# A change to a kernel

A Trainium2 kernel in raw Bass. Each change is traced through the code before it is run; then its result is given, and at the end why.

## The inputs

The reference program's inputs, by name, type and shape:

~~~text
L0_attn_x: float32 [4, 1024, 256]
L0_attn_w_attn: float32 [256, 768]
L0_attn_w_proj: float32 [256, 256]
L0_ffn_wqkv: float32 [2, 256, 1536]
L0_ffn_q_scale: float32 [2, 64]
L0_ffn_k_scale: float32 [2, 64]
L0_ffn_wo: float32 [2, 512, 256]
L0_ffn_ln_g: float32 [2, 256]
L0_ffn_ln_b: float32 [2, 256]
L0_ffn_w1: float32 [2, 256, 1364]
L0_ffn_b1: float32 [2, 1364]
L0_ffn_w2: float32 [2, 682, 256]
L0_ffn_b2: float32 [2, 256]
L1_attn_Wq: float32 [256, 256]
L1_attn_bq: float32 [256]
L1_attn_Wk: float32 [256, 256]
L1_attn_bk: float32 [256]
L1_attn_Wv: float32 [256, 256]
L1_attn_bv: float32 [256]
L1_attn_Wu: float32 [256, 256]
L1_attn_bu: float32 [256]
L1_attn_Wo: float32 [256, 256]
L1_attn_bo: float32 [256]
L1_attn_ln_w: float32 [256]
L1_attn_ln_b: float32 [256]
L1_ffn_W1: float32 [1024, 256]
L1_ffn_b1: float32 [1024]
L1_ffn_W2: float32 [256, 1024]
L1_ffn_b2: float32 [256]
~~~

## The kernel

This version passes the check below. Parts that the changes do not touch are left out, as marked.

~~~python
from contextlib import ExitStack
import numpy as np
import concourse.bass as bass
from concourse import mybir
F32 = mybir.dt.float32
F32R = mybir.dt.float32r
BF16 = mybir.dt.bfloat16
ALU = mybir.AluOpType
ACT = mybir.ActivationFunctionType
AX = mybir.AxisListType
P = 128
B, N, D = 4, 1024, 256
TB = N // P
NT = B * TB
KD = D // P
DEPTH = 2
NRUN = 2 * DEPTH
# ... lines 18 to 21 left out
CH = -(-HID // P)
HTAIL = HID - (CH - 1) * P
TAILG = 64
U = 4
NIT = NT // U
GRP = NIT
# ... lines 28 to 39 left out
OFF = 16
# ... lines 41 to 76 left out
def build(nc, a, out):
    ctx = ExitStack()
    with ctx:
        scope = [ctx]
        def sb(name, shape, dt=F32):
            return scope[-1].enter_context(nc.sbuf_tensor(name, shape, dt))
# ... lines 83 to 122 left out
        s_prepA, s_prepB, s_prepV, s_prepP = sem("prepA"), sem("prepB"), sem("prepV"), sem("prepP")
# ... lines 124 to 135 left out
        V = [sb(f"V{i}", [P, INNER]) for i in range(U)]
# ... lines 137 to 155 left out
        hid = [sb(f"hid{i}", [P, 512]) for i in range(2)]
        hidh, hidl = sb("hid_hi", [P, CH - 1, 512], F32R), sb("hid_lo", [P, CH - 1, 512], F32R)
        hidt = sb("hid_tail", [P, 512], F32R)
        thr = sb("thr", [P, 8])
        tern = sb("tern", [P, 512])
        ones = sb("ones", [P, P])
        tern2 = tern[:, KD * P:].rearrange("p (k f) -> p k f", k=KD)
        W2raw = raw2[:, 0:KD * FF].rearrange("p (k f) -> p k f", k=KD)
        raw_r, raw2_r = tern1_r, tern2_r[:, :].rearrange("p (k f) -> p k f", k=KD)
        tw1 = raw_r[:, 0:CF * D].rearrange("p (c k f) -> p c k f", c=CF, k=KD)
        scope.pop().close()
# ... lines 167 to 173 stand in the diff
        qT_0, kT_0 = sb("linqT0", [P, 4, P]), sb("linkT0", [P, 4, P])
        sb("first_layer_rest", [P, 512])
        h0_0 = sb("h0T_hi0", [P, D], F32R), sb("h0T_lo0", [P, D], F32R)
        h0h, h0l = [h0_0[0], h0_1[0]], [h0_0[1], h0_1[1]]
        ysb, y0 = sb("ysum", [P, 512]), sb("y0", [P, D])
        yTh, yTl = sb("yT0_hi", [P, D], F32R), sb("yT0_lo", [P, D], F32R)
# ... lines 180 to 186 stand in the diff
        va.append(sb("v_one3", [P, H0, 32]))
        Sc = [sb(f"state{i}", [P, P]) for i in range(4)]
        wp_h, wp_l = sb("wproj_hi", [P, KD, D], F32R), sb("wproj_lo", [P, KD, D], F32R)
        sb("hidden_rest", [P, 3080])
        Xn0 = [sb(f"lnx{i}", [P, D]) for i in range(2)]
        st0, mv0, rv0, nm0, nmy = sb("st0", [P, 2, 6]), sb("mv0", [P, 2, 2]), sb("rv0", [P, 2]), sb("nm0", [P, 2]), sb("nmy", [P, 2])
        scope.pop().close()
        scope.append(ExitStack())
        wg_h, wg_l = sb("wgate_hi", [P, 5 * KD * D], F32R), sb("wgate_lo", [P, 5 * KD * D], F32R)
        wgate2 = sb("wgate_o", [P, KD * D])
        sb("kept_bias_rows", [P, 2 * D])
# ... lines 198 to 237 left out
        s_dvHL, s_peW2, s_dvYB, s_peHF, s_sHB, s_mdvY = sem("s_dvHL"), sem("s_peW2"), sem("s_dvYB"), sem("s_peHF"), sem("s_sHB"), sem("s_mdvY")
# ... lines 239 to 251 left out
        everything = [s_prepV, *s_x, s_raw, s_lndvST, s_lndvAG, s_lnplRV, s_lndvXN, s_lnsST, s_prepA, s_prepB, s_small, s_raw2,
# ... lines 253 to 256 left out
                      s_dvGH, s_peG, s_peA, s_acU, s_dvHD, s_xxHH, s_acHH, s_dvHL, s_peW2, s_dvYB, s_peHF, s_sHB, s_mdvY,
# ... lines 258 to 266 left out
        def tensor_program(e):
# ... lines 268 to 275 left out
            def three(o, lh, ll, rh, rl, start, stop):
                e.matmul(o, lh, rh, start=start, stop=False)
                e.matmul(o, lh, rl, start=False, stop=False)
# ... lines 279 to 291 left out
            def prep_A():
                need.update(prep)
# ... lines 294 to 296 left out
            def pass_A(run, ffn_first):
# ... lines 298 to 419 left out
                def slot(T, u):
                    if inside(T - 1):
                        pt_(T - 1, (u - 1) % U, 1)
                    if inside(T - 1):
                        pt_(T - 1, (u - 1) % U, 0)
                    if inside(T):
                        sc_(T, u, 0)
                    if inside(T + 2):
                        qk_(T + 2, (u + 2) % U, 0)
                    if inside(T + 1):
                        tr_(T + 1, (u + 1) % U, 1)
                    if inside(T - 1):
                        pt_(T - 1, (u - 1) % U, 3)
                    if inside(T - 1):
                        pt_(T - 1, (u - 1) % U, 2)
                    if inside(T):
                        sc_(T, u, 1)
                    if inside(T + 3):
                        qk_(T + 3, (u + 3) % U, 1)
                    if inside(T + 2):
                        v_(T + 2, (u + 2) % U)
                    if inside(T - 1):
                        pv_(T - 1, (u - 1) % U, 0)
                    if inside(T - 1):
                        pv_(T - 1, (u - 1) % U, 1)
                    if inside(T - 2):
                        wo_(T - 2, (u - 2) % U)
                    if inside(T + 1):
                        tr_(T + 1, (u + 1) % U, 0)
                    if inside(T + 4):
                        ht(T + 4, (u + 4) % U)
# ... lines 451 to 457 left out
                e.wait_ge(s_prepB, need['B'] + (2 if run else 4) + OFF)
                slot(-2, U - 2)
                e.wait_ge(s_prepB, need['B'] + 5 + OFF)
                if run:
                    e.wait_ge(s_dvYB, U * GRP * run + OFF)
# ... lines 463 to 484 left out
            def loads_F():
# ... lines 486 to 488 left out
                cnt.update(prep)
# ... lines 490 to 494 left out
            def ffn(pas, cb, l0, final=False, next_loads=None, more=False, follow=None):
# ... lines 496 to 538 left out
                def w2_(n, c, par):
# ... lines 540 to 542 left out
                    last = c == nch - 1
                    if l0 and c == 0 and isinstance(n, int) and n == 0:
                        e.wait_ge(s_prepV, need['V'] + OFF)
                        e.wait_ge(s_prepB, need['B'] + OFF)
                        e.wait_ge(s_dvY, NT * (pas + 1) + OFF)
                    if joined and c == 0 and isinstance(n, int) and n == 0:
                        e.wait_ge(s_prepV, cnt['V'] + 5 + OFF)
                        e.wait_ge(s_prepB, cnt['B'] + 2 + OFF)
                    for u in range(U):
# ... lines 552 to 556 left out
                        if opens:
                            e.wait_ge(s_dvYB, U * (G - (1 if l0 or joined and isinstance(n, int) and n == 0 else 2)) + u + 2 + OFF)
                        if not l0:
# ... lines 560 to 562 left out
                            i = e.matmul(o, hidl[:, c % RING, lt], raw2_r[:, :, c * P:(c + 1) * P], start=False, stop=last, skip_group_check=True)
                        elif last:
# ... lines 565 to 570 left out
                        if last:
                            i.then_inc(s_peW2, 1)
                    if not last:
                        i.then_inc(s_peHF, 1)
                def thresholds():
                    e.wait_ge(s_prepA, cnt['A'] + 2 + OFF)
                    e.wait_ge(s_prepB, cnt['B'] + 1 + OFF)
                    e.matmul(bank[5][:, 0:2], ones[:, :], thr[:, 0:2], start=True, stop=True).then_inc(s_prepP, 1)
                def turn(j, o):
                    e.wait_ge(s_prepB, cnt['B'] + 2 * j + 4 + OFF)
# ... lines 581 to 583 left out
                def group(n, par, pending=None, c0=0, c1=nch):
                    first = isinstance(n, int) and n == 0
                    final_ = isinstance(n, int) and n == GRP - 1
                    for c in range(c0, c1):
# ... lines 588 to 601 left out
                        elif final_ and follow:
                            follow(c)
# ... lines 604 to 609 left out
                def rest(pending=None, c0=0):
                    if l0:
# ... lines 612 to 614 left out
                        need.update(prep)
                        next_loads()
# ... lines 617 to 619 left out
                    for c in range(nch - LAG, nch - 1 if ternary else nch):
                        if follow and not ternary:
                            follow(c + LAG)
                        w2_(GRP - 1, c, 1)
                        if joined and c == nch - 2:
                            gate_begin()
                    if ternary:
                        last_w2.append(lambda: w2_(GRP - 1, CH - 1, 1))
                    elif pas > NRUN:
                        e.wait_ge(s_dvYB, U * (G0 + GRP) + OFF)
                if pas > NRUN:
                    return first, lambda c: group(0, 0, None, c, c + 1), lambda: rest(None, EARLY)
                return first, rest
            def loads_lin():
                prep['raw'] += 32
            def linear_attention():
                def ht(T, u):
                    r = u % 2
                    e.wait_ge(z_acXN, T + 1 + OFF)
                    e.wait_ge(z_acV, T + OFF)
                    for k in range(KD):
                        i = e.transpose(bank[1][:, k * P:(k + 1) * P], Xn0[r][:, k * P:(k + 1) * P], identf)
                    i.then_inc(z_peTR, 1)
                def proj(o, th, tl, wh, wl, c0, n):
                    for k in range(KD):
                        lt, c = (slice(k * P, (k + 1) * P), slice(c0, c0 + n))
                        i = three(o, th[:, lt], tl[:, lt], wh[:, k, c], wl[:, k, c], k == 0, k == KD - 1)
                    return i
                def q_(T, u):
                    r = u % 2
# ... lines 650 to 659 left out
                def tr_(T, u, j):
                    r = u % 2
                    e.wait_ge(z_dvQK, T + 1 + OFF)
                    if j == 1:
                        e.wait_ge(z_dvHT, (min(NT, T + 2) if isinstance(T, int) else T + 2) + OFF)
                    x = qkp[r][:, j, :, :].rearrange('p h d -> p (h d)')
                    for c in range(4):
                        i = e.transpose(bank[j][:, c * P:(c + 1) * P], x[:, c * P:(c + 1) * P], identf)
                    i.then_inc((z_peTQ, z_peTK)[j], 1)
                def sc_(T, u):
                    r = u % 2
# ... lines 671 to 676 stand in the diff
                            i = e.matmul(bank[4 + g][:, c * P:(c + 1) * P], kT0[r][rg, c, :], qT0[r][rg, c, :], start=True, stop=True)
                    i.then_inc(z_peAT, 1)
                def delta(T, u):
                    r = u % 2
                    e.wait_ge(z_acV, T + 1 + OFF)
                    e.wait_ge(z_dvQK, T + 1 + OFF)
                    e.wait_ge(z_acSC, T + OFF)
                    for c in range(4):
                        for g in range(4):
                            o = bank[2][32 * g:32 * g + 32, 32 * c:32 * c + 32]
                            i = e.matmul(o, qkp[r][:, 1, 4 * c + g, :], va[u % 4][:, 4 * c + g, :], start=u == 0 and c == 0, stop=True, skip_group_check=True)
# ... lines 688 to 703 left out
                            i = e.matmul(o, va[u % 4][:, 4 * c + g, :], at[r][g][:, c, :], start=u == 0 and c == 0, stop=True, skip_group_check=True)
                    i.then_inc(z_peNU, 1)
                def yb_(T, u):
                    e.wait_ge(z_acCY, T + 1 + OFF)
                    for c in range(4):
                        i = e.transpose(bank[3][:, c * P:(c + 1) * P], ysb[:, c * P:(c + 1) * P], identf)
                    i.then_inc(z_peYB, 1)
                def ty(T, u):
                    e.wait_ge(z_dvY, T + 1 + OFF)
                    for k in range(KD):
                        i = e.transpose(bank[3][:, k * P:(k + 1) * P], y0[:, k * P:(k + 1) * P], identf)
# ... lines 715 to 720 stand in the diff
                        q_(T + 1, (u + 1) % TB)
                    if inside(T - 2):
                        ty(T - 2, (u - 2) % TB)
                    if inside(T + 1):
                        v_(T + 1, (u + 1) % TB)
                        k_(T + 1, (u + 1) % TB)
                    if inside(T - 2):
                        pr(T - 2, (u - 2) % TB)
                    if inside(T + 2):
                        ht(T + 2, (u + 2) % TB)
                    if inside(T):
                        sc_(T, u)
                    if inside(T - 1):
                        num(T - 1, (u - 1) % TB)
                    if inside(T):
                        delta(T, u)
                    if inside(T + 1):
                        tr_(T + 1, (u + 1) % TB, 0)
                    if inside(T - 1):
                        yb_(T - 1, (u - 1) % TB)
                    if inside(T + 1):
                        tr_(T + 1, (u + 1) % TB, 1)
                def sequence(b):
                    for u in range(TB):
                        slot(TB * b + u, u)
                def begin(c):
                    if c == 3:
                        ht(0, 0)
                    if c == 4:
                        e.wait_ge(s_prepA, prep['A'] + 1 + OFF)
                        e.wait_ge(s_prepV, prep['V'] + 1 + OFF)
                        q_(0, 0)
                        k_(0, 0)
                    if c == CH:
                        v_(0, 0)
                    if c == CH + 1:
                        ht(1, 1)
                        e.wait_ge(s_prepB, prep['B'] + 1 + OFF)
                        tr_(0, 0, 0)
                def slots():
                    prep['A'] += 2
# ... lines 762 to 770 stand in the diff
                    for T in range(NT, NT + 2):
                        slot(T, T % TB)
                    e.wait_ge(z_acYN, NT + OFF)
                return slots, begin
            def loads_gate():
                prep['raw'] += 32
                for dst, name in ((wqg, 'L1_attn_Wq'), (wug, 'L1_attn_Wu'), (wog, 'L1_attn_Wo')):
                    prep['raw'] += 16
                for dst, name in ((bkv[:, 0:D], 'bk'), (bkv[:, D:2 * D], 'bv'), (burow, 'bu'), (lnw, 'ln_w'), (lnb, 'ln_b'), (borow, 'bo')):
                    prep['raw2'] += 16
                prep['small'] += 16
            def gated_attention():
# ... lines 783 to 827 left out
                def u_(T):
                    e.wait_ge(g_dvU, T + OFF)
                    if T == 0:
                        e.wait_ge(s_dvYB, U * GRP * (NRUN + 1) + OFF)
# ... lines 832 to 857 left out
                def begin():
                    tr(1)
                    kv(0)
                def slot(T):
                    if is_tile(T + 1) and T:
                        tr(T + 1)
                    if is_tile(T - LAG1):
                        out_(T - LAG1)
                    if is_tile(T) and T:
                        kv(T)
                    if is_tile(T - LAG1 - 2):
                        y_(T - LAG1 - 2)
                    if is_tile(T):
                        u_(T)
                    if is_tile(T - 1):
                        kk(T - 1)
                    if T % 2 == 0 and 4 <= T < NT + 4:
                        q(T // U - 1, T % U // 2)
                    if is_tile(T - LAG1 - 3):
                        pr(T - LAG1 - 3)
                return slot, begin
            loads_A(0)
            first_rest = ffn(NRUN, CH * GRP * NRUN, False)
# ... lines 881 to 883 left out
            linear_slots, linear_begin = linear_attention()
            for c in range(2):
                for l in range(DEPTH):
                    run = DEPTH * c + l
                    more = l + 1 < DEPTH
                    following = (lambda: loads_A(l + 1)) if more else loads_lin if c == 0 else loads_F
# ... lines 890 to 893 left out
                    first, rest = ffn(run, CH * GRP * run, True, next_loads=following, more=more, follow=first_turn if run == NRUN - 1 else None if more else linear_begin)
                    pass_A(run, first)
                    rest()
                if c == 0:
                    linear_slots()
            loads_gate()
            gate_slot, gate_begin = gated_attention()
            first, early, rest = ffn(NRUN + 1, CH * GRP * NRUN + CF * GRP, False, True)
# ... lines 902 to 909 left out
        def scalar_program(e):
# ... lines 911 to 932 left out
            def prep_A():
# ... lines 934 to 938 left out
                need.update(prep)
# ... lines 940 to 1047 left out
            def w1_begin():
                e.wait_ge(s_raw, prep['raw'] + OFF)
                prep['V'] += 2
                need.update(prep)
# ... lines 1052 to 1068 left out
            def loads_F():
# ... lines 1070 to 1072 left out
                cnt.update(prep)
# ... lines 1074 to 1077 left out
            def ffn(pas, cb, l0, final=False, next_loads=None, more=False, follow=None):
# ... lines 1079 to 1126 left out
                def group(n, par, c0=0, c1=nch):
                    first = isinstance(n, int) and n == 0
                    final_ = isinstance(n, int) and n == GRP - 1
                    for c in range(c0, c1):
# ... lines 1131 to 1144 left out
                        if follow and final_:
                            follow(c)
# ... lines 1147 to 1160 left out
                def rest(c0=0):
# ... lines 1162 to 1164 left out
                    if pas > NRUN:
                        e.wait_ge(s_dvYB, U * (G0 + GRP) + OFF)
# ... lines 1167 to 1174 left out
                if l0:
                    prep_w2(pas)
                    next_loads()
# ... lines 1178 to 1180 left out
            def linear_attention():
# ... lines 1182 to 1196 left out
                def rl(T, u):
                    e.wait_ge(z_peQK, T + 1 + OFF)
                    e.activation(mn[:, :], bank[0][:, :], ACT.Relu, scale=-1.0).then_inc(z_acRL, 1)
                def ex_(T, u):
                    e.wait_ge(z_acRL, T + 1 + OFF)
                    e.wait_ge(z_dvQK, T + OFF)
                    e.activation(ex[:, :], mn[:, :], ACT.Exp, scale=-1.0).then_inc(z_acEX, 1)
# ... lines 1204 to 1219 left out
                def slot(T, u):
                    if inside(T - 2):
                        ty(T - 2, (u - 2) % TB)
                    if inside(T + 1):
                        v_(T + 1, (u + 1) % TB)
                        rl(T + 1, (u + 1) % TB)
                        ex_(T + 1, (u + 1) % TB)
                    if inside(T + 2):
                        ht(T + 2, (u + 2) % TB)
                    if inside(T + 3):
                        xn(T + 3, (u + 3) % TB)
                    if inside(T - 3):
                        yn(T - 3, (u - 3) % TB)
                    if inside(T - 1):
                        num(T - 1, (u - 1) % TB)
                    if inside(T + 1):
                        tr_(T + 1, (u + 1) % TB, 0)
                        tr_(T + 1, (u + 1) % TB, 1)
                    if inside(T):
                        state(T, u)
                def sequence(b):
                    for u in range(TB):
                        slot(TB * b + u, u)
                def begin(c):
                    if c == 1:
                        e.wait_ge(s_raw, prep['raw'] + OFF)
                        e.activation(flat(wa_h[:, :, :]), flat(wa), ACT.Copy).then_inc(s_prepA, 1)
                    if c == 2:
                        xn(0, 0)
# ... lines 1249 to 1256 stand in the diff
                    xn(2, 2)
                    tr_(0, 0, 0)
                    e.wait_ge(s_peW2, U * GRP * DEPTH + OFF)
                    e.activation(flat(wp_h[:, :, :]), flat(wp), ACT.Copy).then_inc(s_prepA, 1)
                    tr_(0, 0, 1)
                    prep['A'] += 2
                    prep['B'] += 10
                    prep['V'] += 2
                    loads_A(0)
                    for b in range(B):
                        sequence(b)
                    for T in range(NT, NT + 3):
                        slot(T, T % TB)
                    e.wait_ge(z_acYN, NT + OFF)
                return slots, begin
# ... lines 1272 to 1314 left out
                def slot(T):
                    if is_tile(T + 1):
                        hi(T + 1)
                    if is_tile(T + 2):
                        xn(T + 2)
                    if T % 2 == 1 and 5 <= T < NT + 4:
                        q(T // U - 1, T % U // 2)
                    if is_tile(T - LAG1 - 2):
                        y_(T - LAG1 - 2)
                    if is_tile(T):
                        k_(T)
                    if is_tile(T - LAG1):
                        o_(T - LAG1)
                return slot
            loads_A(0)
            linear_slots, linear_begin = linear_attention()
            for c in range(2):
                for l in range(DEPTH):
                    run = DEPTH * c + l
                    more = l + 1 < DEPTH
                    following = (lambda: loads_A(l + 1)) if more else loads_lin if c == 0 else loads_F
# ... lines 1336 to 1340 left out
                    ffn(run, CH * GRP * run, True, next_loads=following, more=more, follow=linear_begin if run == DEPTH - 1 else None)
                if c == 0:
                    linear_slots()
            loads_gate()
            gate_slot = gated_attention()
            ffn(NRUN, CH * GRP * NRUN, False)
            first, early, rest = ffn(NRUN + 1, CH * GRP * NRUN + CF * GRP, False, True)
# ... lines 1348 to 1354 left out
        def vector_program(e):
# ... lines 1356 to 1410 left out
            def prep_A():
                need.update(prep)
# ... lines 1413 to 1435 left out
            def pass_A(run, finish, ffn_norm, ffn_first):
# ... lines 1437 to 1504 left out
                def extra(it, u):
                    last = isinstance(it, int) and it == NIT - 1
                    if last and u == U - 1:
# ... lines 1508 to 1512 left out
                def slot(T, u):
                    if inside(T - 1):
                        rs_(T - 1, (u - 1) % U, 0)
                    if inside(T + 2):
                        qk_(T + 2, (u + 2) % U, 1)
                    if inside(T + 2):
                        sum_(T + 2, (u + 2) % U, 1)
                    if inside(T - 3):
                        wo_(T - 3, (u - 3) % U)
                    if inside(T + 1):
                        norm_(T + 1, (u + 1) % U, 1)
                    if inside(T - 1):
                        rs_(T - 1, (u - 1) % U, 1)
                    if inside(T + 3):
                        ht(T + 3, (u + 3) % U)
                    if inside(T):
                        sc_(T, u, 1)
                    if inside(T):
                        sc_(T, u, 0)
                    if inside(T + 2):
                        sum_(T + 2, (u + 2) % U, 0)
                    if inside(T + 2):
                        qk_(T + 2, (u + 2) % U, 0)
                    if inside(T - 2):
                        ot_(T - 2, (u - 2) % U)
                    if inside(T):
                        sc_(T, u, 3)
                    if inside(T):
                        sc_(T, u, 2)
# ... lines 1542 to 1548 left out
                e.wait_ge(s_prepB, need['B'] + (0 if run else 3) + OFF)
# ... lines 1550 to 1607 left out
            def loads_F():
# ... lines 1609 to 1611 left out
                cnt.update(prep)
# ... lines 1613 to 1616 left out
            def ffn(pas, cb, l0, final=False, next_loads=None, more=False, follow=None):
# ... lines 1618 to 1681 left out
                def w2_(n, par, u0, u1):
                    G = G0 + n
                    acc = (bank[6], bank[7]) if l0 or par == 0 else (bank[3], bank[5])
                    for u in range(u0, u1):
# ... lines 1686 to 1688 left out
                        if l0:
                            e.tensor_tensor(v, o, v, ALU.add).then_inc(s_dvYB, 1)
                        else:
                            e.scalar_tensor_tensor(v, o, 0.5, v, ALU.mult, ALU.add).then_inc(s_dvYB, 1)
# ... lines 1693 to 1705 left out
                def gated_group(n, par):
                    first = isinstance(n, int) and n == 0
                    more = not (isinstance(n, int) and n == GRP - 1)
                    for c in range(CH):
# ... lines 1710 to 1712 left out
                        if c == 0 and more:
# ... lines 1714 to 1716 left out
                        if c == 2 and more:
                            norm_rows(n + 1)
                        if c == 3 and more:
                            tr(n + 1, 1 - par)
                        if follow and not more:
                            follow(c)
                    if ternary and first:
                        bias_rows()
                def relu_group(n, par, pending=None, c0=0, c1=CF):
                    first = isinstance(n, int) and n == 0
                    more = not (isinstance(n, int) and n == GRP - 1)
                    for c in range(c0, c1):
                        relu_piece(n, c)
                        if pas == NRUN and not more:
# ... lines 1731 to 1742 left out
                        if c == 0 and more:
                            ffn_stats(pas, l0, n + 1, 0, 2)
                        if c == 1 and more:
                            ffn_stats(pas, l0, n + 1, 2, U)
                        if c == 3 and more:
                            norm_rows(n + 1)
                        if c == 5 and more:
# ... lines 1750 to 1759 left out
                def rest(pending=None, c0=0):
                    if l0:
                        prep_w2()
                        e.wait_ge(s_prepB, prep['B'] + OFF)
                        next_loads()
# ... lines 1765 to 1772 left out
                def finish():
                    w2_(GRP - 1, 1, 0, U)
                    e.wait_ge(s_dvYB, U * (G0 + GRP) + OFF)
# ... lines 1776 to 1782 left out
            def linear_attention():
# ... lines 1784 to 1800 left out
                def feat(T, u):
# ... lines 1802 to 1806 left out
                    e.scalar_tensor_tensor(qkp[r][:, :, :, 0:D0].rearrange('p a h d -> p (a h) d'), bank[0][:, :].rearrange('p (x d) -> p x d', d=D0), 0.0, ex[:, :].rearrange('p (x d) -> p x d', d=D0), ALU.max, ALU.add).then_inc(z_dvQK, 1)
# ... lines 1808 to 1841 left out
                def slot(T, u):
                    if inside(T - 2):
                        ty(T - 2, (u - 2) % TB)
                    if inside(T + 3):
                        st_(T + 3, (u + 3) % TB)
                        ag_(T + 3, (u + 3) % TB)
                    if inside(T - 2):
                        pr(T - 2, (u - 2) % TB)
                        ys_(T - 2, (u - 2) % TB)
                    if inside(T + 1):
                        feat(T + 1, (u + 1) % TB)
                    if inside(T + 2):
                        ht(T + 2, (u + 2) % TB)
                    if inside(T - 2):
                        ya_(T - 2, (u - 2) % TB)
                    if inside(T):
                        at_(T, u, 0)
                        at_(T, u, 1)
                        at_(T, u, 2)
                    if inside(T - 1):
                        dn_(T - 1, (u - 1) % TB)
                        rc_(T - 1, (u - 1) % TB)
                        y_(T - 1, (u - 1) % TB)
                    if inside(T):
                        at_(T, u, 3)
                def sequence(b):
                    for u in range(TB):
                        slot(TB * b + u, u)
                def begin(c):
                    if c == 0:
                        for T in range(2):
                            st_(T, T)
                            ag_(T, T)
# ... lines 1875 to 1881 stand in the diff
                    ag_(2, 2)
                    feat(0, 0)
                    ht(1, 1)
                    finish()
                    e.wait_ge(s_prepA, prep['A'] + 2 + OFF)
                    e.tensor_tensor(flat(wp_l[:, :, :]), flat(wp), flat(wp_h[:, :, :]).bitcast(F32), ALU.subtract).then_inc(s_prepV, 1)
                    prep['A'] += 2
                    prep['B'] += 10
                    prep['V'] += 2
                    loads_A(0)
                    for b in range(B):
                        sequence(b)
                    for T in range(NT, NT + 2):
                        slot(T, T % TB)
                    e.wait_ge(z_acYN, NT + OFF)
                return slots, begin
# ... lines 1898 to 1971 left out
                def slot(T):
                    if T == -2:
                        stats1(0)
                    if is_tile(T + 1):
                        lo(T + 1)
                    if is_tile(T - LAG1 - 4):
                        pr(T - LAG1 - 4)
                    if is_tile(T - LAG1):
                        stats2(T - LAG1)
                    if is_tile(T - LAG1 - 1):
                        y_(T - LAG1 - 1)
                    if is_tile(T):
                        kv(T)
                    if is_tile(T):
                        u_(T)
                    if is_tile(T - LAG1 - 2):
                        y_low(T - LAG1 - 2)
                    if T % U == 0 and is_tile(T + U):
                        stats1(T // U + 1)
                    if T % TB == 0 and T >= TB and T <= NT:
                        clamp(T // TB - 1)
                return slot
            loads_A(0)
            first_norm = ffn(NRUN, CH * GRP * NRUN, False)
# ... lines 1996 to 2002 left out
            linear_slots, linear_begin = linear_attention()
            for c in range(2):
                for l in range(DEPTH):
                    run = DEPTH * c + l
                    more = l + 1 < DEPTH
                    following = (lambda: loads_A(l + 1)) if more else loads_lin if c == 0 else loads_F
# ... lines 2009 to 2018 left out
                    norm, first, rest, next_finish = ffn(run, CH * GRP * run, True, next_loads=following, more=more, follow=first_steps if run == NRUN - 1 else None if more else linear_begin)
# ... lines 2020 to 2022 left out
                if c == 0:
                    linear_slots(finish)
# ... lines 2025 to 2027 left out
            stats_, norm, first, early, rest = ffn(NRUN + 1, CH * GRP * NRUN + CF * GRP, False, True)
# ... lines 2029 to 2043 left out
        def gpsimd_program(e):
# ... lines 2045 to 2072 left out
            def rotary(i):
# ... lines 2074 to 2076 left out
                if part == 0:
                    e.tensor_tensor(c_, c_, sc_.unsqueeze(1).to_broadcast([P, TB, DH]), ALU.mult).then_inc(s_prepB, 1)
                elif part == 1:
                    e.tensor_tensor(s_[:, :, 0:hf], s_[:, :, 0:hf], sc_[:, hf:DH].unsqueeze(1).to_broadcast([P, TB, hf]), ALU.mult).then_inc(s_prepB, 1)
                else:
                    e.tensor_tensor(s_[:, :, hf:DH], s_[:, :, hf:DH], sc_[:, 0:hf].unsqueeze(1).to_broadcast([P, TB, hf]), ALU.mult).then_inc(s_prepB, 1)
# ... lines 2083 to 2086 left out
            def first_zeros():
                e.memset(raw2[:, (CH - 1) * D:CH * D], 0.0).then_inc(s_prepB, 1)
                e.memset(kT[:, :, U - 1, :], 0.0).then_inc(s_prepB, 1)
                e.memset(V[U - 1][:, :], 0.0).then_inc(s_prepB, 1)
            def prep_A(run):
                need.update(prep)
# ... lines 2093 to 2097 left out
                if run:
                    e.memset(raw2[:, (CH - 1) * D:CH * D], 0.0).then_inc(s_prepB, 1)
                e.wait_ge(s_prepA, need['A'] + 3 + OFF)
                e.tensor_tensor(wq_l[:, :, w], raw3[:, :, w], wq_h[:, :, w].bitcast(F32), ALU.subtract).then_inc(s_prepB, 1)
                if run:
                    e.wait_ge(s_peW2, U * GRP * run + OFF)
                    e.memset(kT[:, :, U - 1, :], 0.0).then_inc(s_prepB, 1)
                    e.memset(V[U - 1][:, :], 0.0).then_inc(s_prepB, 1)
                e.wait_ge(s_prepA, need['A'] + 4 + OFF)
                e.tensor_tensor(flat(wo_l[:, :, :]), raw2[:, 0:KI * D], flat(wo_h[:, :, :]).bitcast(F32), ALU.subtract).then_inc(s_prepB, 1)
# ... lines 2108 to 2113 left out
            def pass_A(run):
# ... lines 2115 to 2145 left out
                def extra(it, u):
                    last = isinstance(it, int) and it == NIT - 1
                    if u == 1 and (not last):
# ... lines 2149 to 2152 left out
                def slot(T, u):
                    if inside(T + 3):
                        add_(T + 3, (u + 3) % U, 0)
                    if inside(T + 1):
                        pn_(T + 1, (u + 1) % U, 1)
                    if inside(T + 1):
                        pn_(T + 1, (u + 1) % U, 0)
                    if inside(T + 4):
                        add_(T + 4, (u + 4) % U, 1)
                    if inside(T + 1):
                        pn_(T + 1, (u + 1) % U, 3)
                    if inside(T + 1):
                        pn_(T + 1, (u + 1) % U, 2)
                    if inside(T + 4):
                        pow_(T + 4, (u + 4) % U)
# ... lines 2168 to 2196 left out
            def prep_w2():
                e.memset(hidt[:, :].bitcast(F32), 1.0).then_inc(s_prepB, 1)
# ... lines 2199 to 2201 left out
            def loads_F():
# ... lines 2203 to 2205 left out
                cnt.update(prep)
# ... lines 2207 to 2210 left out
            def ffn(pas, cb, l0, final=False, next_loads=None, more=False, follow=None):
                ternary = l0 and pas == NRUN - 1
                merging = l0 and not more
                G0 = GRP * pas
                def cut(j):
# ... lines 2216 to 2221 left out
                    e.tensor_scalar(b_, b_, thr[:, 5:6], None, ALU.is_gt).then_inc(s_prepB, 1)
                    e.wait_ge(s_prepB, cnt['B'] + 2 * j + 3 + OFF)
                    e.tensor_tensor(tern[:, 0:D], a_, tern[:, 0:D], ALU.subtract)
                    e.tensor_tensor(tern2, b_, tern2, ALU.subtract).then_inc(s_prepB, 1)
                def merge(n):
                    e.wait_ge(s_dvYB, U * (G0 + n + 1) + OFF)
                    v, w = (X[:, bass.ds(U * n, U), :], Y[:, bass.ds(U * n, U), :])
                    e.tensor_scalar(flat(w), flat(w), 0.5, None, ALU.mult).then_inc(s_mdvY, 1)
                    e.wait_ge(s_mdvY, 2 * GRP * (pas // DEPTH) + 2 * n + 1 + OFF)
                    e.tensor_tensor(flat(v), flat(v), flat(w), ALU.add).then_inc(s_mdvY, 1)
                def group(n, last):
                    if not last and not (not l0 and isinstance(n, int) and n == 0):
                        ffn_stats(pas, l0, n + 1)
                    elif ternary:
# ... lines 2236 to 2241 stand in the diff
                if l0:
                    prep_w1()
                    prep_w2()
                    next_loads()
                if ternary:
                    e.memset(ones[:, :], 1.0).then_inc(s_prepB, 1)
                    e.memset(bone[:, :].bitcast(F32), 1.0 / TAILG).then_inc(s_prepB, 1)
                group(0, False)
                if more:
                    rotary_tables()
                if merging:
                    for n in range(1, GRP - 1):
                        group(n, False)
# ... lines 2255 to 2266 stand in the diff
                def rv_(T, u):
                    r = u % 2
                    x = slice(r, r + 1)
                    e.wait_ge(z_dvAG, T + 1 + OFF)
                    e.wait_ge(z_acXN, T - 1 + OFF)
                    deviation(rv0[:, x], nm0[:, x], mv0[:, x, :], z_plRV, 4 * T)
                def yr_(T, u):
                    r = u % 2
                    x = slice(r, r + 1)
                    e.wait_ge(z_dvYA, T + 1 + OFF)
                    e.wait_ge(z_acYN, T - 1 + OFF)
# ... lines 2278 to 2280 left out
                    e.tensor_scalar(nm, mv[:, :, 0], -1.0, None, ALU.mult).then_inc(done, 1)
                    e.wait_ge(done, earlier + 2 + OFF)
                    e.tensor_tensor(rv, rv, mhalf[:, 0:1], ALU.pow).then_inc(done, 1)
                    e.wait_ge(done, earlier + 3 + OFF)
                    e.tensor_tensor(nm, nm, rv, ALU.mult).then_inc(done, 1)
                def slot(T, u):
                    if inside(T + 3):
                        rv_(T + 3, (u + 3) % TB)
                    if inside(T - 2):
                        yr_(T - 2, (u - 2) % TB)
                    if isinstance(T, int) and 2 <= T < 8:
# ... lines 2292 to 2303 stand in the diff
                        for x in (2 * i, 2 * i + 1):
# ... lines 2305 to 2320 stand in the diff
                prep['raw'] += 32
                for dst, name in ((wqg, 'L1_attn_Wq'), (wug, 'L1_attn_Wu'), (wog, 'L1_attn_Wo')):
                    prep['raw'] += 16
                for dst, name in ((bkv[:, 0:D], 'bk'), (bkv[:, D:2 * D], 'bv'), (burow, 'bu'), (lnw, 'ln_w'), (lnb, 'ln_b'), (borow, 'bo')):
                    prep['raw2'] += 16
                prep['small'] += 16
            def gated_attention():
                prep['A'] += 1
                prep['V'] += 1
                LAG1 = TB + 2
                NCL = 6
# ... lines 2332 to 2360 left out
                def slot(T):
                    if T == -2:
                        rv_(0)
                    if is_tile(T - LAG1):
                        r2_(T - LAG1)
                    if is_tile(T - 1):
                        o_(T - 1)
                    if is_tile(T):
                        bo(T)
                    if T % U == 0 and is_tile(T + U):
                        rv_(T // U + 1)
                return slot
            loads_A(0)
            linear_slots, linear_begin = linear_attention()
            for c in range(2):
                for l in range(DEPTH):
                    run = DEPTH * c + l
                    more = l + 1 < DEPTH
                    following = (lambda: loads_A(l + 1)) if more else loads_lin if c == 0 else loads_F
                    if run == 0:
                        first_zeros()
                        ln_rstd(0)
                        rotary_tables()
                        ln_rstd(1)
                    prep_A(run)
                    if run == 0:
# ... lines 2387 to 2395 stand in the diff
            for T in SLOTS:
                gate_slot(T)
                if T == NT + 3:
                    ffn_stats(NRUN + 1, False, 0)
                if T - 1 == EARLY_AT[1]:
                    ffn_stats(NRUN + 1, False, 1)
            ffn(NRUN + 1, CH * GRP * NRUN + CF * GRP, False, True)
        def sync_program(e):
            prep = {'raw': 0, 'raw2': 0, 'small': 0, 'A': 0, 'B': 0, 'V': 0, 'P': 0}
            need = {}
            def inside(T):
# ... lines 2407 to 2435 left out
            def prep_A():
                need.update(prep)
# ... lines 2438 to 2442 left out
                e.wait_ge(s_prepB, prep['B'] + OFF)
# ... lines 2444 to 2461 left out
            def pass_A(run):
                def extra(it, u):
                    last = isinstance(it, int) and it == NIT - 1
                    if last and u == 1:
# ... lines 2466 to 2476 left out
                def slot(T, u):
                    if inside(T + 4):
                        ld(run, T + 4, (u + 4) % U)
                    if inside(T - 1):
                        vs_(T - 1, (u - 1) % U)
                    if inside(T - 3):
                        wo_(run, T - 3, (u - 3) % U)
# ... lines 2484 to 2548 left out
            def ffn(pas, cb, l0, final=False, next_loads=None, more=False):
                G0 = GRP * pas
                def w2_(n):
                    G = G0 + n
                    if more or final:
                        e.wait_ge(s_dvYB, U * G + U + OFF)
# ... lines 2555 to 2564 left out
                if l0:
# ... lines 2566 to 2570 left out
                    e.wait_ge(s_prepB, prep['B'] + OFF)
                    next_loads()
# ... lines 2573 to 2575 left out
                if more:
# ... lines 2577 to 2580 left out
                e.wait_ge(s_dvYB, U * (G0 + GRP) + OFF)
                if more:
                    e.wait_ge(s_stb, 16 * GRP * (pas // 2 + 1) + OFF)
                if pas > NRUN:
                    e.wait_ge(s_stb, 16 * GRP * (DEPTH + 1) + OFF)
# ... lines 2586 to 2590 left out
            def linear_attention():
# ... lines 2592 to 2594 left out
                e.wait_ge(s_prepB, prep['B'] + OFF)
# ... lines 2596 to 2602 left out
                def slot(T, u):
                    if inside(T - 3):
                        y_norm(T - 3, (u - 3) % U)
# ... lines 2606 to 2645 left out
            for c in range(2):
                for l in range(DEPTH):
                    run = DEPTH * c + l
                    more = l + 1 < DEPTH
                    following = (lambda: loads_A(l + 1)) if more else loads_lin if c == 0 else loads_F
# ... lines 2651 to 2664 left out
                    ffn(run, CH * GRP * run, True, next_loads=following, more=more)
# ... lines 2666 to 2669 left out
            ffn(NRUN, CH * GRP * NRUN, False)
            gated_attention()
            ffn(NRUN + 1, CH * GRP * NRUN + CF * GRP, False, True)
# ... lines 2673 to 2703 left out
~~~

## The check

Each version is built for the chip and then run in the instruction-level simulator with its race detector on. The run must end, and the outputs must be finite and agree with the reference within bounds. A version can fail by a data race, a semaphore race, a deadlock, NaN or inf, wrong values, a read of memory that it has not written, or a refusal by the build. The simulator fills memory that was never written with NaN and refuses most reads of bytes that still belong to an earlier tile.

## Change 1, to the kernel above

~~~diff
--- before.py
+++ after.py
@@ -167,7 +167,8 @@
         scope.append(ExitStack())
         wa = raw[:, 0:KD * 3 * D].rearrange("p (k n) -> p k n", k=KD)
         wp = raw[:, KD * 3 * D:KD * 4 * D].rearrange("p (k n) -> p k n", k=KD)
-        mn, ex = sb("qk_min", [P, 512]), sb("qk_exp", [P, 512])
+        sb("first_layer_begin", [P, 512])
+        ex = sb("qk_exp", [P, 512])
         h0_1 = sb("h0T_hi1", [P, D], F32R), sb("h0T_lo1", [P, D], F32R)
         qkp_0 = sb("qk_pad0", [P, 2, H0, 32])
         va = [sb(f"v_one{i}", [P, H0, 32]) for i in range(3)]
@@ -180,7 +181,8 @@
         rc, dn = sb("rden", [P, H0]), sb("den", [P, H0])
         sb("second_layer_rest", [P, CH * D - 5 * D - 2 * H0])
         wa_h, wa_l = sb("wattn_hi", [P, KD, 3 * D], F32R), sb("wattn_lo", [P, KD, 3 * D], F32R)
-        sb("turned_rest", [P, 1536])
+        sb("output_weights", [P, 1024])
+        mn = sb("qk_min", [P, 512])
         qkp = [qkp_0, sb("qk_pad1", [P, 2, H0, 32])]
         qT0, kT0 = [qT_0, sb("linqT1", [P, 4, P])], [kT_0, sb("linkT1", [P, 4, P])]
         at = [[sb(f"at{i}_{g}", [P, 4, P]) for g in range(4)] for i in range(2)]
@@ -671,6 +673,9 @@
                     e.wait_ge(z_acTQ, T + 1 + OFF)
                     e.wait_ge(z_acTK, T + 1 + OFF)
                     e.wait_ge(z_dvAT, 4 * T + OFF)
+                    if T == 0:
+                        e.wait_ge(s_prepB, prep['B'] + OFF)
+                        e.wait_ge(s_dvYB, U * GRP * DEPTH + OFF)
                     for c in range(4):
                         for g in range(4):
                             rg = slice(32 * g, 32 * g + 32)
@@ -715,6 +720,8 @@
                     i.then_inc(z_peTY, 1)
                 def pr(T, u):
                     e.wait_ge(z_dvTY, T + 1 + OFF)
+                    if T == 0:
+                        e.wait_ge(s_prepV, prep['V'] + OFF)
                     proj(bank[3][:, 0:D], yTh, yTl, wp_h, wp_l, 0, D).then_inc(z_pePR, 1)
                 def slot(T, u):
                     if inside(T + 1):
@@ -762,9 +769,6 @@
                     prep['B'] += 10
                     prep['V'] += 2
                     tr_(0, 0, 1)
-                    e.wait_ge(s_prepB, prep['B'] + OFF)
-                    e.wait_ge(s_prepV, prep['V'] + OFF)
-                    e.wait_ge(s_dvYB, U * GRP * DEPTH + OFF)
                     loads_A(0)
                     for b in range(B):
                         sequence(b)
@@ -1249,8 +1253,9 @@
                         xn(1, 1)
                     if c == 3:
                         ht(0, 0)
+                    if c == 4:
+                        rl(0, 0)
                 def slots():
-                    rl(0, 0)
                     ex_(0, 0)
                     v_(0, 0)
                     ht(1, 1)
@@ -1875,7 +1880,7 @@
                     if c == 2:
                         e.wait_ge(s_prepA, prep['A'] + 1 + OFF)
                         e.tensor_tensor(flat(wa_l[:, :, :]), flat(wa), flat(wa_h[:, :, :]).bitcast(F32), ALU.subtract).then_inc(s_prepV, 1)
-                    if c == 4:
+                    if c == 3:
                         ht(0, 0)
                 def slots(finish):
                     st_(2, 2)
@@ -2236,6 +2241,8 @@
                         ffn_stats(NRUN, False, 0)
                     if ternary and n:
                         cut(n - 1)
+                    if follow and last:
+                        follow()
                     if merging and n:
                         e.wait_ge(s_dvXN, U * (G0 + (n + 2 if ternary else min(n + 2, GRP))) + OFF)
                         merge(n - 1)
@@ -2255,12 +2262,11 @@
                 else:
                     loop(GRP - 2, lambda i: group(i + 1, False))
                 group(GRP - 1, True)
-                if follow:
-                    follow(lambda: merge(GRP - 1))
                 if ternary:
                     cut(CF - 1)
                     ffn_stats(NRUN, False, 1)
                     merge(GRP - 1)
+                return merge
             def loads_lin():
                 prep['raw'] += 32
             def linear_attention():
@@ -2292,12 +2298,10 @@
                         if T == 2:
                             e.wait_ge(s_small, prep['small'] + OFF)
                         rotary(T - 2)
-                def sequence(b):
-                    for u in range(TB):
-                        slot(TB * b + u, u)
-                def begin(last_merge):
+                def begin():
                     rv_(0, 0)
                     rv_(1, 1)
+                def slots(merge):
                     e.wait_ge(s_peG, CH * GRP * DEPTH + OFF)
                     for i in range(2):
                         e.memset(qkp[i][:, :, :, D0:32], 0.0).then_inc(s_prepB, 1)
@@ -2305,16 +2309,14 @@
                             e.memset(va[x][:, :, D0:VA], 1.0).then_inc(s_prepB, 1)
                             e.memset(va[x][:, :, VA:32], 0.0).then_inc(s_prepB, 1)
                     rv_(2, 2)
-                    last_merge()
-                def slots():
                     prep['A'] += 2
                     prep['B'] += 10
                     prep['V'] += 2
                     loads_A(0)
-                    for b in range(B):
-                        sequence(b)
-                    for T in range(NT, NT + 2):
+                    for T in range(NT + 2):
                         slot(T, T % TB)
+                        if T == 1:
+                            merge(GRP - 1)
                     e.wait_ge(z_acYN, NT + OFF)
                 return slots, begin
             def loads_gate():
@@ -2387,9 +2389,9 @@
                         e.wait_ge(s_small, prep['small'] + OFF)
                     loads_B(l)
                     pass_A(run)
-                    ffn(run, CH * GRP * run, True, next_loads=following, more=more, follow=linear_begin if run == DEPTH - 1 else None)
+                    merge = ffn(run, CH * GRP * run, True, next_loads=following, more=more, follow=linear_begin if run == DEPTH - 1 else None)
                 if c == 0:
-                    linear_slots()
+                    linear_slots(merge)
             loads_gate()
             gate_slot = gated_attention()
             ffn(NRUN, CH * GRP * NRUN, False)
~~~

### Trace

1. Hunks in order.
   - Hunk 1: `qk_min` leaves its slot; `first_layer_begin` [P,512] pads it.
   - Hunk 2: `turned_rest` (1536) becomes `output_weights` (1024) plus `mn` (512).
   - Hunk 3: PE `sc_` at T == 0 gains waits on `s_prepB` and `s_dvYB`.
   - Hunk 4: PE `pr` at T == 0 gains a wait on `s_prepV`.
   - Hunk 5: PE `slots` loses those three waits before `loads_A(0)`.
   - Hunk 6: scalar `rl(0, 0)` moves to `begin(4)`.
   - Hunk 7: vector `ht(0, 0)` moves from c == 4 to c == 3.
   - Hunks 8 to 12: GpSimd calls `follow()` inside the last group, moves the ten memsets into `slots(merge)`, and runs `merge(GRP - 1)` after slot 1.

2. Space. 512+512 stays 1024 in hunk 1 and 1024+512 stays 1536 in hunk 2, so every later address is unchanged.

3. Does the new `mn` sit on bytes still in use? `wattn` is 2·KD·3D = 3072 wide and the next 1024 carries the name `output_weights`; `mn` follows. The first-scope lines there (137 to 155) are left out, so its old tenant is unseen. `rl(0, 0)` waits for `z_peQK`, which PE raises after `q_`/`k_` in its last group, so all PE reads of earlier groups are over. Whether the last group still reads there is not shown.

4. Hunks 6 and 7: is there a cycle? Scalar `begin(4)` waits for PE `begin(4)`. That waits for `s_prepA`+1 (scalar c == 1), `s_prepV`+1 (vector c == 2) and presumably the turned tile from scalar c == 3 and vector c == 3. Vector c == 3 waits for PE `ht(0,0)` at c == 3. Each edge goes to an equal or earlier c, and the printed lines form no cycle.

5. GpSimd `begin`. `rv_(0,0)` waits for `z_dvAG` 1, from vector `begin(0)`, which is in the last group and follows nothing that needs `merge(GRP - 2)` on the printed lines. `rv_` order stays 0, 1, 2, so the `4 * T` counts hold. `rv0` and `nm0` follow `hidden_rest` (3080 = hidl 2560 + hidt 512 + thr 8) and `lnx` (512, on `tern`), so by that count they lie on `ones`, used only in the ternary pass.

6. Memsets: 2 × (1 + 2 × 2) = 10, matching `prep['B'] += 10`. The first is `qkp[0]`, matching PE's `prep['B'] + 1` before `tr_(0, 0, 0)`. They still wait for `s_peG`. `merge` comes from `ffn` of run 1 and is called once, with `s_mdvY` in order. Tiles 28 to 31 are first needed near slot 25.

7. Removed PE waits: the work now ahead of them in slot 0 is `q_(1)`, `v_(1)`, `k_(1)`, `ht(2)`. `rl` reads bank 0 and `ht` writes bank 1. The same functions ran for earlier tiles in `begin`, before the old waits. `sc_` uses banks 4 to 7; the W2 accumulators are banks 6 and 7, covered by `s_dvYB` ≥ 4·8·2 = 64. `delta` and `tr_(1)` come after `sc_(0)`, so they inherit its waits. `pr(0)` runs in slot 2.

8. Do the moved waits have the same numbers? The old line read `prep['B']` before `loads_A(0)`. The new one is evaluated when `sc_(0)` is emitted, inside `sequence(0)`, after `loads_A(0)`. The question is whether `loads_A` changes `prep['B']`; its body is left out, but the counts constrain it.

9. Count run 0 on `s_prepB`. GpSimd issues `first_zeros()` (3 increments), then `rotary_tables()`, then `prep_A`. Each `rotary` part increments `s_prepB` once; three parts for two tables give 6, matching `2 <= T < 8` calling `rotary(T - 2)` six times. So wq_l is increment 3+6+1 = 10 and wo_l is 11. PE waits `need['B'] + 4` for run 0, then `need['B'] + 5`. These name wq_l and wo_l only if `need['B']` is 6. Vector's `need['B'] + 3` is then 9, the zeros and all rotary. With `need['B']` = 0, PE's 4 would be met by a rotary increment.

10. Who puts 6 there? `need.update(prep)` opens `prep_A`, and in the printed main programs `loads_A(0)` comes before it. Later runs agree: with `run` set, vector waits `need['B'] + 0` and PE `+ 2` (the raw2 memset, wq_l), so rotary is already counted. For run 2 the rotary parts run in GpSimd's linear slots, while `slots` adds only the 10 memsets and then calls `loads_A(0)`. On PE, vector and sync, `next_loads()` also comes after a wait on `prep['B']` or a `need.update(prep)`, which suits a call that raises `prep['B']`. So `loads_A` very probably adds 6.

11. Run it. With base b, PE `sc_(0)` now waits for `s_prepB` ≥ b+10+6. The ten memsets arrive; the other six come from GpSimd slots 2 to 7. GpSimd slot 1 runs `rv_(4)`, which waits for `z_dvAG` 5. That is vector `ag_(4)` in vector slot 1. Vector slot 0 first runs `at_(0, 0, 0)`, which consumes the scores of `sc_(0)` (`z_peAT`). PE is stopped before those matmuls. The loop is PE on GpSimd rotary, GpSimd on vector slot 1, vector on PE scores.

12. Could another increment close the gap? The printed `s_prepB` increments are GpSimd's, and its queue is stuck in slot 1. The Trainium skill's hang page names this as an unsatisfiable set of semaphore waits. `pr(0)` would matter similarly only if `loads_A` changed `prep['V']`, which is not shown.

13. Weighing. Layout, merge and memset moves close on the printed lines, except `mn`'s old tenant. The moved `prep['B']` read meets a count six too high, on every schedule, at the first linear tile. An unseen link is the body of `loads_A`, which the counts of step 9 pin well. The forecast is a hang with PE waiting in `sc_(0)`.

Verdict before the run: it deadlocks (chance of passing: 13 in 100).

### Result

The version deadlocked.

~~~text
DeadlockException: Deadlock detected!
simulate(): machine quiescent with 10 timeline(s) still parked — deadlock:
  Core 0: PE waits for PL, PL waits for DVE, DVE waits for PE.
  The program has branches, so an instruction said to be still to come may never run.
  Core 0: PE is stuck at I-5555 (EventSemaphore, just before kernel.py:682): prepB (Sem104) is 50 and must be >= 56. PL I-33980 (TensorTensor, kernel.py:2083) would add 1, but comes 17 instructions after I-33952, where PL is stuck; 41 more instructions would add to it.
  Core 0: PL is stuck at I-33952 (EventSemaphore, just before kernel.py:2286): z_dvAG (Sem202) is 20 and must be >= 21. DVE I-26328 (BNStatsAggregate, kernel.py:1801) would add 1, but comes 12 instructions after I-26310, where DVE is stuck; 35 more instructions would add to it.
  Core 0: DVE is stuck at I-26310 (EventSemaphore, just before kernel.py:1817): z_peAT (Sem216) is 16 and must be >= 17. PE I-5571 (Matmult, kernel.py:682) would add 1, but comes 16 instructions after I-5555, where PE is stuck; 31 more instructions would add to it.
  Core 0: SP is stuck at I-36795 (DMACopy, kernel.py:2604): z_acYN (Sem234) is 16 and must be >= 1
~~~

## Trying a fix

Steps 8 to 11 found it: PE stops in `sc_(0)` with prepB at 50, needing 56, the six rotary increments too many. The repair must read the count before `loads_A(0)`; a snapshot does so without relying on the six. The moved `prep['V']` read takes it too.

~~~diff
--- before.py
+++ after.py
@@ -636,4 +636,5 @@
                 prep['raw'] += 32
             def linear_attention():
+                ready = {}
                 def ht(T, u):
                     r = u % 2
@@ -675,5 +676,5 @@
                     e.wait_ge(z_dvAT, 4 * T + OFF)
                     if T == 0:
-                        e.wait_ge(s_prepB, prep['B'] + OFF)
+                        e.wait_ge(s_prepB, ready['B'] + OFF)
                         e.wait_ge(s_dvYB, U * GRP * DEPTH + OFF)
                     for c in range(4):
@@ -722,5 +723,5 @@
                     e.wait_ge(z_dvTY, T + 1 + OFF)
                     if T == 0:
-                        e.wait_ge(s_prepV, prep['V'] + OFF)
+                        e.wait_ge(s_prepV, ready['V'] + OFF)
                     proj(bank[3][:, 0:D], yTh, yTl, wp_h, wp_l, 0, D).then_inc(z_pePR, 1)
                 def slot(T, u):
@@ -770,4 +771,5 @@
                     prep['V'] += 2
                     tr_(0, 0, 1)
+                    ready.update(prep)
                     loads_A(0)
                     for b in range(B):
~~~

The snapshot holds the ten memsets but no later rotary increment, so PE needs prepB at 50, which the message shows it has reached, and `sc_(0)` can feed the Vector engine. `pr(0)` keeps the old V count. No tile moves. What remains is whatever the hang hid: the later merge, the old tenant of `mn`, or a bank use before the moved `s_dvYB` wait. These look sound on the printed lines, so a pass is likely. Chance of passing: 85 in 100.

The patched version passed the check.

The run confirms that a target copied before `loads_A(0)` lets the linear tiles and the rest of the program finish; no chip ran it. The patch cures the fault and gives up nothing: the waits stay in `sc_` and `pr`, so the overlap is kept. That the six came from `loads_A` rests on its left-out body. The run did not test the `ready['V']` hunk alone, so the need for it is not proven.

## Why change 1 failed

The deciding rule comes from the order of the code: a count read when an instruction is emitted includes everything added by then. Before the change, PE's `slots` read `prep['B']` above `loads_A(0)`, and that position protected the wait. The Trainium skill's page on debugging hangs lists unsatisfiable semaphore waits as a cause of hangs, so a chip would be expected to hang too.

The trace in hindsight. The forecast was right. Steps 8 to 11 decided it and hold: the late read of `prep['B']`, the count of six rotary parts, and the loop from PE to GpSimd to vector.

Step 10 inferred the unprinted body of `loads_A`; the shortfall of six bears it out. Step 4's "presumably the turned tile" also rested on left-out lines, and PE reaching `sc_(0)` shows that those `begin` pieces ran.

Step 3's doubt about the old tenant of `mn` was not settled by the message. The patched version keeps that placement and passed with the race detector on. Step 12's doubt about `pr(0)` was not reached in the failing run, and the patched version takes that count from before `loads_A(0)` as well, so it stays open whether `loads_A` changes `prep['V']`.

To carry over. When a wait whose target is read from a running build-time counter moves to a later point of emission, list the calls now emitted before it that advance the counter. Then check whether the increments they announce depend on the instruction being held.
